# Moving part of the w_fc reload (raw rows 4 and 5) from the experts phase to the end of the time-mix phase, with the matching waits

A Trainium2 kernel in raw Bass, reviewed for correctness before it was run.

## The reference

~~~python
import numpy as np
import jax
import jax.numpy as jnp
def _softmax(x, axis=-1):
    return jax.nn.softmax(x, axis=axis)
def _gelu(x):
    return jax.nn.gelu(x, approximate=True)
def _silu(x):
    return jax.nn.silu(x)
def _sigmoid(x):
    return jax.nn.sigmoid(x)
def _layernorm(x, axis=-1, eps=1e-05):
    m = jnp.mean(x, axis=axis, keepdims=True)
    v = jnp.var(x, axis=axis, keepdims=True)
    return (x - m) / jnp.sqrt(v + eps)
def _scatter_add(tgt, idx, src, axis=0):
    return tgt.at[idx].add(src)
def _segment_sum(src, seg, n):
    return jax.ops.segment_sum(src, seg, n)
kernel_name = 'mk_decoder_preln_d1_seqx_r4_96f840'
def setup_inputs(seed: int=0):
    np.random.seed(seed)
    _w = jnp.asarray
    def _rec_inputs():
        import jax
        import jax.numpy as jnp
        _rk = jax.random.key(seed)
        x = -0.000125 + 0.9999 * jax.random.normal(jax.random.fold_in(_rk, 1), (4, 512, 512), jnp.float32)
        _lenS = 512 - jax.random.randint(jax.random.fold_in(_rk, 7), (4,), 0, max(1, 512 // 4) + 1, jnp.int32)
        _lenS2 = 512 - jax.random.randint(jax.random.fold_in(_rk, 8), (4,), 0, max(1, 512 // 4) + 1, jnp.int32)
        itok_BxS_13_99985 = jax.random.randint(jax.random.fold_in(_rk, 11), (4, 512), 13, 99986, jnp.int32)
        _ctx_2048P = jax.random.normal(jax.random.fold_in(_rk, 12), (4, 16, 512), jnp.float32)
        _ctx_2048c = jax.random.dirichlet(jax.random.fold_in(_rk, 512), 0.3 * jnp.ones((16,), jnp.float32), (4, 512))
        _ctx_2048t = jnp.einsum('bsk,bkd->bsd', _ctx_2048c, _ctx_2048P)
        _ctx_2048t = _ctx_2048t * jax.lax.rsqrt(jnp.mean(jnp.square(_ctx_2048t)) + 1e-12) * 0.953939
        ctx_2048 = 6.82029e-06 + 0.0200006 * (_ctx_2048t + 0.3 * jax.random.normal(jax.random.fold_in(_rk, 612), (4, 512, 512), jnp.float32))
        return (x, itok_BxS_13_99985, ctx_2048)
    x, itok_BxS_13_99985, ctx_2048 = _rec_inputs()
    def _L0_attn_setup():
        import jax, jax.numpy as jnp
        import numpy as np
        B, T, C, H = (4, 512, 512, 32)
        N = C // H
        N_LAYER, LAYER_ID = (24, 12)
        EPS = 1e-05 * 64
        key = jax.random.key(seed)
        ks = jax.random.split(key, 8)
        r01 = LAYER_ID / (N_LAYER - 1)
        r10 = 1.0 - LAYER_ID / N_LAYER
        ddd = np.arange(C, dtype=np.float64) / C
        maa_k = (1.0 - ddd ** r10).astype(np.float32)
        maa_v = (1.0 - (ddd ** r10 + 0.3 * r01)).astype(np.float32)
        maa_r = (1.0 - ddd ** (0.5 * r10)).astype(np.float32)
        maa_g = maa_r.copy()
        h = np.arange(H, dtype=np.float64)
        time_decay = (-6.0 + 5.0 * (h / (H - 1)) ** (0.7 + 1.3 * r01)).astype(np.float32)
        time_faaaa = (r01 * (1.0 - h / (H - 1))).astype(np.float32)
        s = C ** (-0.5)
        lin = lambda k: jax.random.normal(k, (C, C), jnp.float32) * s
        z = jnp.zeros((C,), jnp.float32)
        return dict(x=jax.random.normal(ks[0], (B, T, C), jnp.float32), Wr=lin(ks[1]), br=z, Wk=lin(ks[2]), bk=z, Wv=lin(ks[3]), bv=z, Wg=lin(ks[4]), bg=z, Wo=lin(ks[5]), bo=z, ln_g=jnp.ones((C,), jnp.float32), ln_b=z, maa_k=jnp.asarray(maa_k), maa_v=jnp.asarray(maa_v), maa_r=jnp.asarray(maa_r), maa_g=jnp.asarray(maa_g), time_decay=jnp.asarray(time_decay), time_faaaa=jnp.asarray(time_faaaa))
    _L0_attn_all = _L0_attn_setup()
    _L0_attn_in = {k: v for k, v in _L0_attn_all.items() if k in ('Wr', 'br', 'Wk', 'bk', 'Wv', 'bv', 'Wg', 'bg', 'Wo', 'bo', 'ln_g', 'ln_b', 'maa_k', 'maa_v', 'maa_r', 'maa_g', 'time_decay', 'time_faaaa')}
    del _L0_attn_all
    def _L0_xattn_setup():
        import jax, jax.numpy as jnp
        import numpy as np
        B, S, D = (4, 1024, 512)
        E = 4
        F = 2048 // E
        VOCAB = 25000
        key = jax.random.key(seed)
        k1, k2, k3, k4, k5 = jax.random.split(key, 5)
        hidden_states = jax.random.normal(k1, (B, S, D), dtype=jnp.float32)
        token_ids = jax.random.randint(k2, (B, S), 0, VOCAB, dtype=jnp.int64)
        Wg = jax.random.normal(k3, (E, F, D), dtype=jnp.float32) * 0.02
        Wu = jax.random.normal(k4, (E, F, D), dtype=jnp.float32) * 0.02
        Wd = jax.random.normal(k5, (E, D, F), dtype=jnp.float32) * 0.02
        return {'hidden_states': hidden_states, 'token_ids': token_ids, 'Wg': Wg, 'Wu': Wu, 'Wd': Wd}
    _L0_xattn_all = _L0_xattn_setup()
    _L0_xattn_in = {k: v for k, v in _L0_xattn_all.items() if k in ()}
    del _L0_xattn_all
    def _L0_ffn_setup():
        import jax, jax.numpy as jnp
        import numpy as np
        TURBO_BLOCK_SIZE = 64
        TURBO_MSE_BITS = 5
        QMAX = 2 ** (TURBO_MSE_BITS - 1) - 1
        SHRINKS = np.linspace(0.4, 1.0, 16)
        def mse_quant_dequant(w):
            O, I = w.shape
            wb = w.reshape(O, I // TURBO_BLOCK_SIZE, TURBO_BLOCK_SIZE)
            amax = jnp.max(jnp.abs(wb), axis=-1, keepdims=True)
            base = jnp.maximum(amax, 1e-08) / QMAX
            best_err = jnp.full(amax.shape, jnp.inf, dtype=w.dtype)
            best_scale = base
            for s in SHRINKS:
                scale = base * jnp.asarray(s, dtype=w.dtype)
                deq = jnp.clip(jnp.round(wb / scale), -QMAX, QMAX) * scale
                err = jnp.sum((deq - wb) ** 2, axis=-1, keepdims=True)
                upd = err < best_err
                best_err = jnp.where(upd, err, best_err)
                best_scale = jnp.where(upd, scale, best_scale)
            deq = jnp.clip(jnp.round(wb / best_scale), -QMAX, QMAX) * best_scale
            return deq.reshape(O, I)
        def turbo_linear(x, w):
            wq = w + jax.lax.stop_gradient(mse_quant_dequant(w) - w)
            return x @ wq.T
        key = jax.random.key(seed)
        k1, k2, k3 = jax.random.split(key, 3)
        dim, mlp_mult = (512, 4)
        hidden = mlp_mult * dim
        x = jax.random.normal(k1, (4, 512, dim), dtype=jnp.float32)
        w_fc = jax.random.normal(k2, (hidden, dim), dtype=jnp.float32) * 0.02
        w_proj = jax.random.normal(k3, (dim, hidden), dtype=jnp.float32) * 0.02
        return {'x': x, 'w_fc': w_fc, 'w_proj': w_proj}
    _L0_ffn_all = _L0_ffn_setup()
    _L0_ffn_in = {k: v for k, v in _L0_ffn_all.items() if k in ('w_fc', 'w_proj')}
    del _L0_ffn_all
    return {'x': x, 'itok_BxS_13_99985': itok_BxS_13_99985, 'ctx_2048': ctx_2048, 'L0_attn_Wr': _L0_attn_in['Wr'], 'L0_attn_br': _L0_attn_in['br'], 'L0_attn_Wk': _L0_attn_in['Wk'], 'L0_attn_bk': _L0_attn_in['bk'], 'L0_attn_Wv': _L0_attn_in['Wv'], 'L0_attn_bv': _L0_attn_in['bv'], 'L0_attn_Wg': _L0_attn_in['Wg'], 'L0_attn_bg': _L0_attn_in['bg'], 'L0_attn_Wo': _L0_attn_in['Wo'], 'L0_attn_bo': _L0_attn_in['bo'], 'L0_attn_ln_g': _L0_attn_in['ln_g'], 'L0_attn_ln_b': _L0_attn_in['ln_b'], 'L0_attn_maa_k': _L0_attn_in['maa_k'], 'L0_attn_maa_v': _L0_attn_in['maa_v'], 'L0_attn_maa_r': _L0_attn_in['maa_r'], 'L0_attn_maa_g': _L0_attn_in['maa_g'], 'L0_attn_time_decay': _L0_attn_in['time_decay'], 'L0_attn_time_faaaa': _L0_attn_in['time_faaaa'], 'L0_ffn_w_fc': _L0_ffn_in['w_fc'], 'L0_ffn_w_proj': _L0_ffn_in['w_proj']}
def reference(x, itok_BxS_13_99985, ctx_2048, L0_attn_Wr, L0_attn_br, L0_attn_Wk, L0_attn_bk, L0_attn_Wv, L0_attn_bv, L0_attn_Wg, L0_attn_bg, L0_attn_Wo, L0_attn_bo, L0_attn_ln_g, L0_attn_ln_b, L0_attn_maa_k, L0_attn_maa_v, L0_attn_maa_r, L0_attn_maa_g, L0_attn_time_decay, L0_attn_time_faaaa, L0_ffn_w_fc, L0_ffn_w_proj):
    import jax
    import jax.numpy as jnp
    def _L0_attn_ref(x, Wr, br, Wk, bk, Wv, bv, Wg, bg, Wo, bo, ln_g, ln_b, maa_k, maa_v, maa_r, maa_g, time_decay, time_faaaa):
        import jax, jax.numpy as jnp
        import numpy as np
        B, T, C, H = (4, 512, 512, 32)
        N = C // H
        N_LAYER, LAYER_ID = (24, 12)
        EPS = 1e-05 * 64
        Bx, Tx, Cx = x.shape
        Q = 64 if Tx % 64 == 0 else 128 if Tx % 128 == 0 else Tx
        nc = Tx // Q
        xx = jnp.pad(x, ((0, 0), (1, 0), (0, 0)))[:, :Tx] - x
        xk = x + xx * maa_k
        xv = x + xx * maa_v
        xr = x + xx * maa_r
        xg = x + xx * maa_g
        r = (xr @ Wr.T + br).reshape(Bx, Tx, H, N).transpose(0, 2, 1, 3)
        k = (xk @ Wk.T + bk).reshape(Bx, Tx, H, N).transpose(0, 2, 3, 1)
        v = (xv @ Wv.T + bv).reshape(Bx, Tx, H, N).transpose(0, 2, 1, 3)
        g = jax.nn.silu(xg @ Wg.T + bg)
        w = jnp.exp(-jnp.exp(time_decay))
        u = time_faaaa
        t = jnp.arange(Q)
        ws = (w ** Q)[None, :, None, None]
        wkv = (w[:, None] ** (Q - 1 - t))[None, :, None, :]
        wb = (w[:, None] ** t)[None, :, :, None]
        diff = t[:, None] - t[None, :]
        pw = w[:, None, None] ** jnp.maximum(diff - 1, 0)
        Wm = jnp.where(diff > 0, pw, jnp.where(diff == 0, u[:, None, None], 0.0))
        r_c = r.reshape(Bx, H, nc, Q, N).transpose(2, 0, 1, 3, 4)
        k_c = k.reshape(Bx, H, N, nc, Q).transpose(3, 0, 1, 2, 4)
        v_c = v.reshape(Bx, H, nc, Q, N).transpose(2, 0, 1, 3, 4)
        def step(state, chunk):
            rr, kk, vv = chunk
            att = rr @ kk * Wm
            y = att @ vv + rr @ state * wb
            state = ws * state + kk * wkv @ vv
            return (state, y)
        state0 = jnp.zeros((Bx, H, N, N), x.dtype)
        _, ys = jax.lax.scan(step, state0, (r_c, k_c, v_c))
        y = ys.transpose(1, 2, 0, 3, 4).reshape(Bx, H, Tx, N)
        y = y.transpose(0, 2, 1, 3).reshape(Bx, Tx, Cx)
        z = y.reshape(Bx * Tx, H, N)
        mu = z.mean(-1, keepdims=True)
        var = z.var(-1, keepdims=True)
        zn = ((z - mu) * jax.lax.rsqrt(var + EPS)).reshape(Bx, Tx, Cx)
        y = (zn * ln_g + ln_b) * g
        return y @ Wo.T + bo
    def _L0_xattn_ref(hidden_states, token_ids, Wg, Wu, Wd):
        import jax, jax.numpy as jnp
        import numpy as np
        B, S, D = (4, 1024, 512)
        E = 4
        F = 2048 // E
        VOCAB = 25000
        tokens_per_expert = VOCAB // E
        tid = jnp.clip(token_ids, 0, VOCAB - 1)
        expert_ids = jnp.minimum(tid // tokens_per_expert, E - 1)
        out = jnp.zeros_like(hidden_states)
        for e in range(E):
            g = jax.nn.silu(jnp.einsum('bsd,fd->bsf', hidden_states, Wg[e]))
            u = jnp.einsum('bsd,fd->bsf', hidden_states, Wu[e])
            y = jnp.einsum('bsf,df->bsd', g * u, Wd[e])
            out = jnp.where((expert_ids == e)[..., None], y, out)
        return out
    def _L0_ffn_ref(x, w_fc, w_proj):
        import jax, jax.numpy as jnp
        import numpy as np
        TURBO_BLOCK_SIZE = 64
        TURBO_MSE_BITS = 5
        QMAX = 2 ** (TURBO_MSE_BITS - 1) - 1
        SHRINKS = np.linspace(0.4, 1.0, 16)
        def mse_quant_dequant(w):
            O, I = w.shape
            wb = w.reshape(O, I // TURBO_BLOCK_SIZE, TURBO_BLOCK_SIZE)
            amax = jnp.max(jnp.abs(wb), axis=-1, keepdims=True)
            base = jnp.maximum(amax, 1e-08) / QMAX
            best_err = jnp.full(amax.shape, jnp.inf, dtype=w.dtype)
            best_scale = base
            for s in SHRINKS:
                scale = base * jnp.asarray(s, dtype=w.dtype)
                deq = jnp.clip(jnp.round(wb / scale), -QMAX, QMAX) * scale
                err = jnp.sum((deq - wb) ** 2, axis=-1, keepdims=True)
                upd = err < best_err
                best_err = jnp.where(upd, err, best_err)
                best_scale = jnp.where(upd, scale, best_scale)
            deq = jnp.clip(jnp.round(wb / best_scale), -QMAX, QMAX) * best_scale
            return deq.reshape(O, I)
        def turbo_linear(x, w):
            wq = w + jax.lax.stop_gradient(mse_quant_dequant(w) - w)
            return x @ wq.T
        h = jnp.maximum(turbo_linear(x, w_fc), 0.0)
        return turbo_linear(h * h, w_proj)
    x = x + _L0_attn_ref(_layernorm(x, axis=-1), L0_attn_Wr, L0_attn_br, L0_attn_Wk, L0_attn_bk, L0_attn_Wv, L0_attn_bv, L0_attn_Wg, L0_attn_bg, L0_attn_Wo, L0_attn_bo, L0_attn_ln_g, L0_attn_ln_b, L0_attn_maa_k, L0_attn_maa_v, L0_attn_maa_r, L0_attn_maa_g, L0_attn_time_decay, L0_attn_time_faaaa)
    x = x + _L0_xattn_ref(_layernorm(x, axis=-1), itok_BxS_13_99985, ctx_2048, ctx_2048, ctx_2048)
    x = x + _L0_ffn_ref(_layernorm(x, axis=-1), L0_ffn_w_fc, L0_ffn_w_proj)
    return x
_drawn_inputs = setup_inputs
def setup_inputs(seed=0):
    import zlib
    import numpy as np
    out = dict(_drawn_inputs(seed))
    spreads = {'L0_attn_br': (0.0, 0.1),
     'L0_attn_bk': (0.0, 0.1),
     'L0_attn_bv': (0.0, 0.1),
     'L0_attn_bg': (0.0, 0.1),
     'L0_attn_bo': (0.0, 0.1),
     'L0_attn_ln_g': (1.0, 0.2),
     'L0_attn_ln_b': (0.0, 0.3)}
    factors = {'L0_attn_time_faaaa': 3.886}
    for name, (base, spread) in spreads.items():
        noise = np.random.default_rng([zlib.crc32(name.encode()), seed]).standard_normal(out[name].shape)
        drawn = base * np.exp(spread * noise) if base else spread * noise
        out[name] = jnp.asarray(drawn.astype(out[name].dtype))
    for name, factor in factors.items():
        out[name] = (out[name] * factor).astype(out[name].dtype)
    return out
~~~

## The kernel before

This version passed the check below.

Parts that the change does not touch are left out, as marked.

~~~python
import math
from contextlib import ExitStack
import numpy as np
import concourse.bass as bass
from concourse import mybir
F32 = mybir.dt.float32
F32R = mybir.dt.float32r
I32 = mybir.dt.int32
I8 = mybir.dt.int8
U32 = mybir.dt.uint32
ALU = mybir.AluOpType
ACT = mybir.ActivationFunctionType
X = mybir.AxisListType.X
ds = bass.ds
P = 128
B, T, C = 4, 512, 512
H, N = 32, 16
Q = 64
NCH = T // Q
G = C // P
TT = T // P
NT = B * TT
E = 4
VOCAB = 25000
SLOT_TILES = NT + E
HID = 2048
HC = HID // P
LN_EPS = 1e-5
GN_EPS = 1e-5 * 64
MAGIC = 12582912.0
QMAX = 15
BLK = 64
SHRINKS = np.linspace(0.4, 1.0, 16).astype(np.float32)[10:]
NS = len(SHRINKS)
QW = 1024
ROW_AT = 640
ROW_EX = HID - 2 * ROW_AT
RAW_BYTES = 16 * 512 * 4
TINY = 1e-8
BIG_LAM = 1e30
# ... lines 41 to 44 left out
def allocate(nc, ctx):
    k = Shared()
    def sb(name, shape, dt=F32):
        return ctx.enter_context(nc.sbuf_tensor(name, [P, *shape], dt))
# ... lines 49 to 58 left out
    k.W = [ctx.enter_context(nc.psum_tensor(f"work{i}", [P, 512], F32)) for i in range(4)]
    k.A = [ctx.enter_context(nc.psum_tensor(f"scores{i}", [P, 512], F32)) for i in range(4)]
    def dram(name, shape, dt=F32):
        return nc.dram_tensor(name, shape, dt).ap()
# ... lines 63 to 69 left out
def allocate_time_mix(nc, ctx, k):
    def sb(name, shape, dt=F32):
        return ctx.enter_context(nc.sbuf_tensor(name, [P, *shape], dt))
# ... lines 73 to 77 left out
class Area:
    def __init__(self, nc, at, size):
        self.nc, self.at, self.end = nc, at, at + size
    def place(self, name, shape, dt=F32, p=P):
        t = self.nc.alloc_sbuf_tensor_at(name, [p, *shape], dt, offset=self.at)
        self.at += -(-math.prod(shape) * (1 if dt == I8 else 4) // 32) * 32
        assert self.at <= self.end, name
        return t
VEC_NAMES = ["br", "bk", "bv", "bg", "ln_g", "ln_b", "maa_r", "maa_k", "maa_v", "maa_g"]
BR, BK, BV, BG, LNG, LNB, MAA = 0, 1, 2, 3, 4, 5, 6
class QuantSignals:
    def __init__(self, nc, ctx):
        def sem(kind):
            return ctx.enter_context(nc.semaphore("q_" + kind))
# ... lines 92 to 95 left out
class Quant:
    D, ERR, Y, DEQ, PICK, STORED = 2, 2, 2, 1, 12, 16
# ... lines 98 to 120 left out
    def out(self, n):
        return self.y[:] if self.y_of is None else self.y_of(n)
    def magnitudes(self, j):
        return self.a[j % len(self.a)][:]
# ... lines 125 to 214 left out
PROJ_NEXT = [("q_base", 2), ("ln",), ("tr",), ("xt",), ("xx",), ("mix", 4), ("mix", 5), ("q_mag", 2)]
PROJ_FIRST = [("ln",), ("tr",), ("xt",), ("xx",), ("weights",), ("mix", 4), ("mix", 5), ("q_base", 2), ("q_mag", 2)]
PROJ_STEPS = [
# ... lines 218 to 225 left out
PROJ_LAST = [x for x in PROJ_STEPS if x not in PROJ_NEXT and x not in (("q_round", 1), ("q_deq", 1))]
PROJ_LAST.insert(PROJ_LAST.index(("evac", 0, 1)) + 1, ("wo",))
LAST_TILE = 2 * B - 1
WT_BYTES, X_BYTES, SETUP_BYTES, KEEP_BYTES = 4 * G * C * 4, 24608, 22016, 10752
TM_BYTES = WT_BYTES + X_BYTES + SETUP_BYTES + KEEP_BYTES
def front(nc, ctx, block, k, q, a, wo, zone_at, tm_at, first_loads, proj_done, mixed, out_stored, wt_done):
    if True:
        def sem(name):
            return ctx.enter_context(nc.semaphore(name))
# ... lines 235 to 289 left out
        N_CONST = 21
        WO = 4 * G
# ... lines 292 to 392 left out
        def _(act):
            s = nc.scalar
            def weight_copies(lo, hi):
                for u in range(lo, hi):
                    w, ic = divmod(u, G)
                    dst = wo if w == 4 else wt[w]
                    act.wait_ge(wt_filled, u + 1)
                    s.activation(dst[:, ic, :], k.W[u % 4][:], ACT.Copy).then_inc(wt_done, 1)
            def steps(b, script):
                for step, *arg in script:
# ... lines 403 to 418 left out
                    elif step == "evac":
                        m, half = arg
                        for oc in (2 * half, 2 * half + 1):
                            act.wait_ge(proj_filled, 16 * b + 4 * m + oc + 1 + 16)
                            act.wait_ge(out_stored[oc], 16 * (4 * b + m + 1))
                            s.activation(out[oc][:], (k.W, k.A)[m % 2][oc][:], ACT.Silu if m == 3 else ACT.Identity,
                                         bias=k.bv_c[:, oc:oc + 1] if m == 2 else k.cols[:, m, oc:oc + 1]).then_inc(proj_done, 1)
            for i, name in enumerate(VEC_NAMES):
                act.dma_start(vecs[G * i:G * i + G, :], a[name].rearrange("(g p) -> g p", p=P)).then_inc(vecs_in, 16)
# ... lines 428 to 447 left out
        def _(dve):
# ... lines 449 to 454 left out
            def steps(b, script):
                for step, *arg in script:
# ... lines 457 to 483 left out
                    elif step == "mix":
                        m = arg[0]
                        M = 4 * b + m
# ... lines 487 to 555 left out
        def _(pe):
            t = nc.tensor
            def weight_transposes(lo, hi):
                for u in range(lo, hi):
# ... lines 560 to 564 left out
                    for oc in range(G):
                        if w == 2:
                            m = t.matmul(k.W[u % 4][:, P * oc:P * oc + P], w_nat[w][:, oc, P * ic:P * ic + P],
                                         centre[:], start=True, stop=True)
                        else:
                            m = t.transpose(k.W[u % 4][:, P * oc:P * oc + P], w_nat[w][:, oc, P * ic:P * ic + P], k.ident[:])
                    m.then_inc(wt_filled, 1)
# ... lines 572 to 627 left out
SP_ORDER = order("""
    ld_rkv0+ ld_t0+ ld_g1 ld_g2 ld_rkv1+ ld_c ld_x ld_rkv2+ st_t0 ld_g3 ld_t1+ ld_rkv3+ st_t1 ld_g0+ st_x tail+
""")
POOL_ORDER = order("""
    rw0+ tail+ tobase0+ xbias grid1 rw1+ tobase1+ rw2+ deq1 grid0+ rw3+ scat left deq0+
""")
ACT_ORDER = order("""
# ... lines 635 to 639 left out
DVE_ORDER = order("""
# ... lines 641 to 646 left out
PE_ORDER = order("""
# ... lines 648 to 650 left out
EARLIER = 64
def time_mix(nc, k, signals, a, wo, raw, raw_at, raw_in, zone_hi, zone_lo, zone_at, tm_at, at_hi, at_lo, fc_in, scattered):
    ctx = ExitStack()
    with ctx:
# ... lines 655 to 663 left out
        def sem(name):
            return ctx.enter_context(nc.semaphore("at_" + name))
# ... lines 666 to 688 left out
        stat_step, var_ln, rstd_ready, h_ready, slots_now = sem("stat_step"), sem("var_ln"), sem("rstd_ready"), sem("h_ready"), sem("slots_now")
        turned, at_hi_ready, at_lo_ready = sem("turned"), sem("at_hi_ready"), sem("at_lo_ready")
        rows_left = sem("rows_left")
        x_v = a["x"].rearrange("b (t p) c -> b p t c", p=P)
        x1_v = k.x1.rearrange("(b t p) c -> b p t c", b=B, p=P)
        w_v = a["w_proj"].rearrange("(i p) x -> i p x", p=P)
        deq_v = k.proj_deq.rearrange("(i p) x -> i p x", p=P)
        fc_v = k.fc_deq.rearrange("(i u p) d -> i p u d", u=4, p=P)
        fc_rows = k.fc_deq.rearrange("(n p r) i -> n p (r i)", p=P, r=2)
        N0 = 2 * B
        proj_done, mixed, wt_done = sem("proj_done"), sem("mixed"), sem("wt_done")
        out_stored = [sem(f"out_stored{i}") for i in range(G)]
        block = ctx.enter_context(nc.Block())
        def last(body):
            return isinstance(body, int) and body == B - 1
        def at_place(t, u):
            return t[:, 4 * (u // 4):4 * (u // 4) + 4, P * (u % 4):P * (u % 4) + P]
        def four(bank):
            return bank[:].rearrange("p (c n) -> p c n", c=4)
        def done(eng, s, n):
            eng.wait_ge(s, n + EARLIER)
        def bank_of(kind, g, x=0):
            return k.W[ring[(kind, g, x)] % 4]
        def program(eng, script, step):
            for kind, i, ahead in script:
                if ahead:
                    step(-1, 0, kind, i)
            with eng.Fori(0, B - 1) as b:
                for kind, i, ahead in script:
                    step(b, b + 1 if ahead else b, kind, i)
            for kind, i, ahead in script:
                if not ahead:
                    step(B - 1, B - 1, kind, i)
        def load_unit(sp, b, g):
            for m in (1, 2, 0):
                sp.dma_start(rkv[g % 2][:, m, :], k.rkvg[m, ds(b, 1), g].rearrange("o p t -> p (o t)")).then_inc(loaded[g % 2], 16)
        def load_gate(sp, b, g):
            sp.dma_start(gate[g % 2][:], k.rkvg[3, ds(b, 1), g].rearrange("o p t -> p (o t)")).then_inc(gate_in[g % 2], 16)
        def load_search(sp, b, j):
            q.load(sp, w_v[ds(b, 1), :, ROW_AT * j:ROW_AT * j + ROW_AT].rearrange("o p x -> p (o x)"), N0 + 2 * b + j, j)
        def first_loads(sp):
            for i in range(G):
                sp.wait_ge(out_stored[i], 16 * (4 + 1))
            load_unit(sp, 0, 0)
            load_unit(sp, 0, 1)
            for g in range(2):
                if ("ld_g", [g], 1) in SP_ORDER:
                    load_gate(sp, 0, g)
            sp.wait_ge(mixed, 16 * B + 16)
            load_search(sp, 0, 0)
        bo_in, zeroed = front(nc, ctx, block, k, q_front, a, wo, zone_at, tm_at, first_loads, proj_done, mixed, out_stored, wt_done)
        @block.sync
        def _(sp):
            def step(body, b, kind, i):
                g = i[0] if i else 0
                U, p = 4 * b + g, g % 2
                if isinstance(body, int) and body < 0 and (kind in ("ld_rkv", "ld_g") and g < 2 or kind == "ld_t" and g < 1):
                    return
                if kind == "ld_rkv":
                    done(sp, kbd_ready, 2 * U - 2)
                    done(sp, vbd_ready, 2 * U - 2)
                    sp.sem_inc(passed, 1)
                    done(sp, rw_ready, U - 1)
                    done(sp, scores_filled, 4 * U - 4)
                    sp.sem_inc(passed, 1)
                    load_unit(sp, b, g)
                elif kind == "ld_g":
                    done(sp, gated, U - 1)
                    load_gate(sp, b, g)
                elif kind == "ld_t":
                    load_search(sp, b, g)
                elif kind == "tail":
                    if isinstance(body, int) and body < 0:
                        for i in range(G):
                            sp.wait_ge(out_stored[i], 16 * (4 * B + 1))
                        sp.wait_ge(bo_in, 16)
                        sp.wait_ge(zeroed, 16 * B)
                        q_front.store(sp, fc_rows[LAST_TILE], LAST_TILE)
                elif kind == "st_t":
                    q.store(sp, deq_v[ds(b, 1), :, ROW_AT * g:ROW_AT * g + ROW_AT].rearrange("o p x -> p (o x)"), N0 + 2 * b + g)
                elif kind == "ld_c":
                    sp.wait_ge(q.stored, 16 * N0 + q.STORED)
                    sp.dma_start(raw(4 * b, 4), a["ctx"][ds(b, 1)].rearrange("o (f p) d -> p (o f) d", p=P)).then_inc(raw_in, 16)
                elif kind == "ld_x":
                    done(sp, h_ready, 4 * b)
                    done(sp, x1_stored, 16 * b)
                    sp.sem_inc(passed, 1)
                    sp.dma_start(xb[:], x_v[ds(b, 1)].rearrange("o p t c -> p (o t) c")).then_inc(x_loaded, 16)
                elif kind == "st_x":
                    done(sp, x1_ready, 4 * b + 4)
                    sp.sem_inc(passed, 1)
                    sp.dma_start(x1_v[ds(b, 1)].rearrange("o p t c -> p (o t) c"), xb[:]).then_inc(x1_stored, 16)
            sp.sem_inc(x1_stored, EARLIER)
            sp.wait_ge(proj_done, 16 * B + 8)
            program(sp, SP_ORDER, step)
            sp.wait_ge(turned, 4)
            sp.dma_start(raw(0, 4), fc_v[0]).then_inc(fc_in[0], 16)
            done(sp, x1_stored, 16 * B)
            sp.wait_ge(q.stored, 16 * 4 * B + q.STORED)
        @block.gpsimd
        def _(pool):
            g_ = nc.gpsimd
            def step(body, b, kind, i):
                g = i[0] if i else 0
                U, p = 4 * b + g, g % 2
                n = N0 + 2 * b + g
                if kind == "rw":
                    pool.wait_ge(loaded[p], 48 * (2 * b + g // 2 + 1))
                    done(pool, y_filled, U - 1)
                    g_.tensor_tensor(rw[p][:].rearrange("p (c t) -> p c t", t=Q), rkv[p][:, 0, :].rearrange("p (c t) -> p c t", t=Q),
                                     bc(k.wb[:, g:g + 1, :], NCH, Q), ALU.mult).then_inc(rw_ready, 1)
                elif kind == "tobase":
                    q.to_base(pool, n, i[0])
                elif kind == "grid":
                    q.to_grid(pool, n, i[0])
                elif kind == "deq":
                    q.from_grid(pool, n)
                elif kind == "xbias":
                    pool.wait_ge(x_loaded, 16 * b + 16)
                    g_.tensor_tensor(xb[:], xb[:], k.bo[:].unsqueeze(1).to_broadcast([P, TT, C]), ALU.add).then_inc(xb_ready, 1)
                elif kind == "scat":
                    g_.tensor_copy(slot_now[:], k.slot[:, ds(4 * b, 4)]).then_inc(slots_now, 1)
                    pool.wait_ge(slots_now, 5 * b + 1)
                    for t in range(TT):
                        done(pool, h_ready, 4 * b + t + 1)
                        if t:
                            pool.wait_ge(slots_now, 5 * b + t + 1)
                        g_.tensor_tensor(pause_p[:], k.eps[:, 0:1], k.eps[:, 0:1], ALU.mult).then_inc(slots_now, 1)
                        g_.indirect_dma_start(k.h_sorted[:, :], bass.IndirectOffsetOnAxis(slot_now[:, t:t + 1], 0),
                                              h[:, t, :], None).then_inc(scattered, 16)
                elif kind == "tail":
                    if isinstance(body, int) and body < 0:
                        q_front.from_grid(pool, LAST_TILE)
                elif kind == "left" and not last(body):
                    pool.wait_ge(scattered, 64 * b + 64)
                    pool.sem_inc(rows_left, 1)
            pool.sem_inc(rows_left, EARLIER)
            pool.sem_inc(rw_ready, EARLIER)
            program(pool, POOL_ORDER, step)
        @block.scalar
        def _(act):
            s = nc.scalar
            for x in (kbd_ready, vbd_ready, vn_ready, u_ready, yc_ready, sq_ready, gvar_ln, grstd):
                act.sem_inc(x, EARLIER)
            s.preload_act_table_set("natural_log_exp_and_others")
            def step(body, b, kind, i):
                g = i[0] if i else 0
                U, p = 4 * b + g, g % 2
                n = N0 + 2 * b + g
                if kind == "turn":
                    if last(body):
                        u = i[0]
                        done(act, y_filled, 4 * B)
                        act.wait_ge(turned, u + 1)
                        s.activation(at_place(at_hi, u), four(k.A[u % 4]), ACT.Copy).then_inc(at_hi_ready, 1)
                elif kind == "mag":
                    q.magnitude(act, n, g)
                elif kind == "pos":
                    q.position(act, n, g, i[1])
                elif kind == "sqr":
                    q.square(act, n, i[1])
                elif kind == "kbd":
                    act.wait_ge(loaded[p], 48 * (2 * b + g // 2 + 1))
                    done(act, scores_filled, 4 * U - 4)
                    done(act, kn_filled, 2 * U - 2)
                    for par in range(2):
                        s.activation(kbd[p][:, :, par, :], rkv[p][:, 1, :].rearrange("p (c t) -> p c t", t=Q), ACT.Copy,
                                     scale=k.par[:, par:par + 1]).then_inc(kbd_ready, 1)
                elif kind == "vbd":
                    act.wait_ge(loaded[p], 48 * (2 * b + g // 2 + 1))
                    done(act, vn_filled, 2 * U - 2)
                    for par in range(2):
                        s.activation(vbd[p][:, :, par, :], rkv[p][:, 2, :].rearrange("p (c t) -> p c t", t=Q), ACT.Copy,
                                     scale=k.par[:, par:par + 1]).then_inc(vbd_ready, 1)
                elif kind == "vn":
                    done(act, y_filled, U - 1)
                    for x in range(2):
                        done(act, vn_filled, 2 * U + x + 1)
                        s.activation(vn[p][:, 4 * x:4 * x + 4, :], bank_of("vn", g, x)[:].rearrange("p (c n) -> p c n", c=4),
                                     ACT.Copy).then_inc(vn_ready, 1)
                elif kind == "uT":
                    done(act, u_filled, U + 1)
                    done(act, scanned, U)
                    s.activation(uT[:].rearrange("p n c -> p c n"),
# ... lines 873 to 900 left out
        def _(dve):
# ... lines 902 to 908 left out
            def step(body, b, kind, i):
                g = i[0] if i else 0
                U, p = 4 * b + g, g % 2
                n = N0 + 2 * b + g
# ... lines 913 to 987 left out
        def _(pe):
# ... lines 989 to 991 left out
            def released(b, kind, g, x):
                V = 4 * b + g
# ... lines 994 to 1010 left out
            def step(body, b, kind, i):
                g = i[0] if i else 0
                U, p = 4 * b + g, g % 2
                if kind == "kT":
# ... lines 1015 to 1066 left out
                elif kind == "turn":
                    if last(body):
                        u = i[0]
                        pe.wait_ge(raw_in, 16 * E)
                        if u < 4:
                            done(pe, attm_ready, 16 * B)
                        else:
                            pe.wait_ge(at_lo_ready, u - 3)
                        for j in range(4):
                            m = t_.transpose(k.A[u % 4][:, P * j:P * j + P], raw(u, 1)[:, 0, P * j:P * j + P], k.ident[:])
                        m.then_inc(turned, 1)
                elif kind == "wo":
                    t = i[0]
                    done(pe, gated, 4 * b + 4)
                    w = bank(body, "wo", 0, t)
                    tok = slice(P * t, P * t + P)
                    for g in range(G):
                        m = t_.matmul(w[:], yg[:, g, tok], wo[:, g, :], start=(g == 0), stop=(g == G - 1))
                    m.then_inc(wo_filled, 1)
            pe.wait_ge(proj_done, 16 * B + 8)
            program(pe, PE_ORDER, step)
def work_bank_uses():
    uses = []
    for kind, i, ahead in PE_ORDER:
        if kind in ("kT", "vT"):
            uses += [({"kT": "kn", "vT": "vn"}[kind], i[0], x, ahead) for x in range(2)]
        elif kind in ("u", "y", "var"):
            uses.append((kind, i[0], 0, ahead))
        elif kind == "wo":
            uses.append((kind, 0, i[0], ahead))
    assert len(uses) % 4 == 0
    return uses
bank_uses = work_bank_uses()
ring = {u[:3]: i for i, u in enumerate(bank_uses)}
USED_TILES = NT + E - 1
SEARCH_PERIOD = 8
SEARCH_DVE = order("""
    base0 gap gap err0 gap err1 gap sums0 err2 gap sums1 err3 gap sums2 err4 gap sums3 err5 gap sums4 gap sums5 pick gap gap round
""")
SEARCH_ACT = order("""
    gap mag pos0 gap pos1 gap sqr0 pos2 gap sqr1 pos3 gap sqr2 pos4 gap sqr3 pos5 gap sqr4 gap sqr5
""")
def search_steps(script, gap):
    out = []
    for n in reversed(range(B)):
        at = SEARCH_PERIOD * n
        for kind, i, _ in script:
            if kind == "gap":
                at += 1
            elif at == gap:
                out.append((kind, n, i[0] if i else 0))
    return out
def experts(nc, k, at_hi, at_lo, fc_hi, fc_lo, raw, raw_t, w_proj, signals, fc_in, pj_in, scattered):
    ctx = ExitStack()
    with ctx:
        def two(name, shape, dt=F32):
            return [ctx.enter_context(nc.sbuf_tensor(f"{name}{i}", [P, *shape], dt)) for i in range(2)]
        def sem(name):
            return ctx.enter_context(nc.semaphore("ex_" + name))
        N0 = 4 * B
        hn, gu, yo = two("ex_h", [C]), two("ex_gu", [C]), two("ex_y", [C])
        hh, hl, gh, gl = two("ex_hT_hi", [4, P], F32R), two("ex_hT_lo", [4, P], F32R), two("ex_guT_hi", [4, P], F32R), two("ex_guT_lo", [4, P], F32R)
        loaded, stored = [sem(f"loaded{i}") for i in range(2)], [sem(f"stored{i}") for i in range(2)]
        fc_filled, fc_hi_ready, fc_lo_ready = sem("fc_filled"), sem("fc_hi_ready"), sem("fc_lo_ready")
        hT_filled, hT_hi, hT_lo, p_filled, silu_ready, gu_ready = sem("hT_filled"), sem("hT_hi"), sem("hT_lo"), sem("p_filled"), sem("silu_ready"), sem("gu_ready")
        guT_filled, guT_hi, guT_lo, y_filled, y_ready = sem("guT_filled"), sem("guT_hi"), sem("guT_lo"), sem("y_filled"), sem("y_ready")
        hT_bank, p_bank, guT_bank, y_bank, fc_bank = k.W[0:2], k.W[2:4], k.A[0:2], k.A[2], k.A[3]
        def sb(name, shape, dt=F32):
            return ctx.enter_context(nc.sbuf_tensor(name, [P, *shape], dt))
        q = Quant(nc, sb, k, signals, "e", ROW_EX, 1,
                  lambda n: raw_t[:, 4 * (n - N0):4 * (n - N0) + 4].rearrange("p u x -> p (u x)")[:, 2 * ROW_AT:].rearrange("p (b e) -> p b e", e=BLK))
        w_v = w_proj.rearrange("(i p) x -> i p x", p=P)
        EARLY = 6
        early_banks = [k.A[3], k.A[2], k.A[1], k.A[0], k.W[3], k.W[2]]
        h_v = k.h_sorted.rearrange("(t p) d -> t p d", p=P)
        y_v = k.y_sorted.rearrange("(t p) d -> t p d", p=P)
        pj_v = k.proj_deq.rearrange("(i p) x -> i p x", p=P)
        tiles = range(USED_TILES)
        def four(ap):
            return ap[:].rearrange("p (c n) -> p c n", c=4)
        def bank_of_fc(n):
            return early_banks[n] if n < EARLY else fc_bank
        def fc_place(t, n):
            return t[:, :, P * n:P * n + P]
        block = ctx.enter_context(nc.Block())
        @block.sync
        def _(sp):
            def load_search(n):
                q.load(sp, w_v[n, :, 2 * ROW_AT:], N0 + n, n % 2)
            fc_v = k.fc_deq.rearrange("(i u p) d -> i p u d", u=4, p=P)
            sp.wait_ge(scattered, 64 * B)
            for n in range(2):
                sp.dma_start(hn[n][:], h_v[n]).then_inc(loaded[n], 16)
            load_search(0)
            for i in range(1, 4):
                for u in range(4):
                    sp.dma_start(raw(4 * i + u, 1), fc_v[i, :, u:u + 1]).then_inc(fc_in[i], 16)
                if i == 1:
                    load_search(1)
            def load_pj(i):
                sp.wait_ge(fc_filled, 4 * i + 4)
                sp.dma_start(raw(4 * i, 4).rearrange("p u x -> p (u x)")[:, 0:2 * ROW_AT], pj_v[i, :, 0:2 * ROW_AT]).then_inc(pj_in[i], 16)
            for n in tiles:
                if n + 2 < USED_TILES:
                    sp.wait_ge(hT_filled, n + 1)
                    sp.dma_start(hn[n % 2][:], h_v[n + 2]).then_inc(loaded[n % 2], 16)
                if n:
                    sp.wait_ge(y_ready, n)
                    sp.dma_start(y_v[n - 1], yo[(n - 1) % 2][:]).then_inc(stored[(n - 1) % 2], 16)
                if n == 2:
                    load_pj(0)
                    load_pj(1)
                elif n in (6, 10):
                    load_search(2 + n // 10)
                    load_pj(2 + n // 10)
            n = USED_TILES
            sp.wait_ge(y_ready, n)
            sp.dma_start(y_v[n - 1], yo[(n - 1) % 2][:]).then_inc(stored[(n - 1) % 2], 16)
            for s in range(2):
                sp.wait_ge(stored[s], 16 * ((n + 1 - s) // 2))
        @block.gpsimd
        def _(pool):
            q.to_base(pool, N0, 0)
            for n in range(B):
                if n + 1 < B:
                    q.to_base(pool, N0 + n + 1, (n + 1) % 2)
                pool.wait_ge(fc_filled, 4 * n + 4)
                q.to_grid(pool, N0 + n, n % 2)
                q.from_grid(pool, N0 + n)
        @block.tensor
        def _(pe):
            t = nc.tensor
            def transposed(done, bank, src):
                for j in range(4):
                    m = t.transpose(bank[:, P * j:P * j + P], src[:, P * j:P * j + P], k.ident[:])
                m.then_inc(done, 1)
            def product(done, bank, lh, ll, n):
                e = pe.value_load(k.expert[0:1, n:n + 1], min_val=0, max_val=E - 1)
                for c in range(4):
                    wh = at_hi[:, ds(4 * e + c, 1), :].rearrange("p o f -> p (o f)")
                    wl = at_lo[:, ds(4 * e + c, 1), :].rearrange("p o f -> p (o f)")
                    t.matmul(bank[:], lh[:, c, :], wh, start=(c == 0), stop=False)
                    t.matmul(bank[:], lh[:, c, :], wl, start=False, stop=False)
                    m = t.matmul(bank[:], ll[:, c, :], wh, start=False, stop=(c == 3))
                m.then_inc(done, 1)
            def h_transposed(n):
                pe.wait_ge(loaded[n % 2], 16 * (n // 2 + 1))
                if n >= 2:
                    pe.wait_ge(hT_lo, n - 1)
                transposed(hT_filled, hT_bank[n % 2], hn[n % 2])
            def second(n):
                pe.wait_ge(guT_hi, n + 1)
                pe.wait_ge(guT_lo, n + 1)
                if n:
                    pe.wait_ge(y_ready, n)
                product(y_filled, y_bank, gh[n % 2], gl[n % 2], n)
            def matrix_transposed(n):
                pe.wait_ge(fc_in[n // 4], 16 if n < 4 else 64)
                if n >= EARLY:
                    pe.wait_ge(fc_lo_ready, n)
                transposed(fc_filled, bank_of_fc(n), raw(n, 1)[:, 0])
            for n in range(EARLY):
                matrix_transposed(n)
            h_transposed(0)
            for n in tiles:
                pe.wait_ge(hT_hi, n + 1)
                pe.wait_ge(hT_lo, n + 1)
                if n == 0:
                    pe.wait_ge(fc_lo_ready, EARLY)
                if n >= 2:
                    pe.wait_ge(gu_ready, n - 1)
                product(p_filled, p_bank[n % 2], hh[n % 2], hl[n % 2], n)
                if n + 1 < USED_TILES:
                    h_transposed(n + 1)
                if n + EARLY < 16:
                    matrix_transposed(n + EARLY)
                if n:
                    second(n - 1)
                pe.wait_ge(gu_ready, n + 1)
                if n >= 2:
                    pe.wait_ge(guT_lo, n - 1)
                transposed(guT_filled, guT_bank[n % 2], gu[n % 2])
            second(USED_TILES - 1)
        @block.scalar
        def _(act):
            a_ = nc.scalar
            def h_hi(n):
                act.wait_ge(hT_filled, n + 1)
                if n >= 2:
                    act.wait_ge(p_filled, n - 1)
                a_.activation(hh[n % 2][:], four(hT_bank[n % 2]), ACT.Copy).then_inc(hT_hi, 1)
            def y_out(n):
                act.wait_ge(y_filled, n + 1)
                if n >= 2:
                    act.wait_ge(stored[n % 2], 16 * (n // 2))
                a_.activation(yo[n % 2][:], y_bank[:], ACT.Copy).then_inc(y_ready, 1)
            a_.preload_act_table_set("silu_and_others")
            def search(gap):
                for kind, n, s in search_steps(SEARCH_ACT, gap):
                    if kind == "mag":
                        q.magnitude(act, N0 + n, n % 2)
                    elif kind == "pos":
                        q.position(act, N0 + n, n % 2, s)
                    elif kind == "sqr":
                        q.square(act, N0 + n, s)
            def matrix_hi(n):
                act.wait_ge(fc_filled, n + 1)
                a_.activation(fc_place(fc_hi, n), four(bank_of_fc(n)), ACT.Copy).then_inc(fc_hi_ready, 1)
            for n in range(EARLY):
                matrix_hi(n)
            h_hi(0)
            for n in tiles:
                act.wait_ge(p_filled, n + 1)
                if n >= 2:
                    act.wait_ge(guT_filled, n - 1)
                a_.activation(gu[n % 2][:], p_bank[n % 2][:], ACT.Silu).then_inc(silu_ready, 1)
                if n + 1 < USED_TILES:
                    h_hi(n + 1)
                if n + EARLY < 16:
                    matrix_hi(n + EARLY)
                search(2 * n)
                if n:
                    y_out(n - 1)
                act.wait_ge(guT_filled, n + 1)
                if n >= 2:
                    act.wait_ge(y_filled, n - 1)
                a_.activation(gh[n % 2][:], four(guT_bank[n % 2]), ACT.Copy).then_inc(guT_hi, 1)
                search(2 * n + 1)
            y_out(USED_TILES - 1)
        @block.vector
        def _(dve):
            v = nc.vector
            def h_lo(n):
                dve.wait_ge(hT_hi, n + 1)
                if n >= 2:
                    dve.wait_ge(p_filled, n - 1)
                v.tensor_tensor(hl[n % 2][:], four(hT_bank[n % 2]), hh[n % 2][:].bitcast(F32), ALU.subtract).then_inc(hT_lo, 1)
            def matrix_lo(n):
                dve.wait_ge(fc_hi_ready, n + 1)
                v.tensor_tensor(fc_place(fc_lo, n), four(bank_of_fc(n)), fc_place(fc_hi, n).bitcast(F32), ALU.subtract).then_inc(fc_lo_ready, 1)
            def search(gap):
                for kind, n, s in search_steps(SEARCH_DVE, gap):
                    if kind == "base":
                        q.base_scale(dve, N0 + n, n % 2, 2 * B + n // 2 + 1)
# ... lines 1311 to 1316 left out
                    elif kind == "round":
                        q.round_clip(dve, N0 + n)
            for n in range(EARLY):
                matrix_lo(n)
            h_lo(0)
            for n in tiles:
                dve.wait_ge(silu_ready, n + 1)
                v.tensor_tensor(gu[n % 2][:], p_bank[n % 2][:], gu[n % 2][:], ALU.mult).then_inc(gu_ready, 1)
                if n + 1 < USED_TILES:
                    h_lo(n + 1)
                if n + EARLY < 16:
                    matrix_lo(n + EARLY)
                search(2 * n)
                dve.wait_ge(guT_hi, n + 1)
# ... lines 1331 to 1334 left out
FB = 512
FT = FB // P
NBLK = B * T // FB
LAG = 2
def ffn(nc, k, out, fc_hi, fc_lo, pj_hi, pj_lo, raw_t, raw_at, pj_in):
    ctx = ExitStack()
    with ctx:
        def sb(name, shape, dt=F32):
            return ctx.enter_context(nc.sbuf_tensor("ff_" + name, [P, *shape], dt))
        def sem(name):
            return ctx.enter_context(nc.semaphore("ff_" + name))
# ... lines 1346 to 1365 left out
        def hT_bank(n, t):
            return k.A[t] if n == 0 else tr_bank[t % 2]
        def pt_place(t, n):
            i, u = n // 4, n % 4
            return t[:, 4 * u:4 * u + 4, P * i:P * i + P]
        LN_AT, TR_AT = 3, 9
        STEPS = NBLK * HC
# ... lines 1373 to 1560 left out
def decoder_block(nc, a, out):
    with ExitStack() as ctx:
        k = allocate(nc, ctx)
        raw_in = ctx.enter_context(nc.semaphore("raw_in"))
        fc_in, pj_in = ([ctx.enter_context(nc.semaphore(f"{n}{i}")) for i in range(4)] for n in ("fc_in", "pj_in"))
        scattered = ctx.enter_context(nc.semaphore("scattered"))
        raw_t = ctx.enter_context(nc.sbuf_tensor("raw", [P, 16, 512], F32, side="right"))
        raw_at = nc.sbuf_top
        zone = ExitStack()
        zone_hi, zone_lo = (zone.enter_context(nc.sbuf_tensor(n, [P, 16 * 512], F32, side="right")) for n in ("zone_hi", "zone_lo"))
# ... lines 1571 to 1573 left out
        signals = QuantSignals(nc, ctx)
        def raw(n, count):
            return raw_t[:, n:n + count] if isinstance(n, int) else raw_t[:, ds(n, count)]
        with ExitStack() as part:
            allocate_time_mix(nc, part, k)
            wo = part.enter_context(nc.sbuf_tensor("wo", [P, G, C], F32))
            part.enter_context(nc.sbuf_tensor("time_mix_area", [P, TM_BYTES // 4], F32, side="right"))
            time_mix(nc, k, signals, a, wo, raw, raw_at, raw_in, zone_hi, zone_lo, zone_at, nc.sbuf_top, at_hi, at_lo, fc_in, scattered)
        with ExitStack() as part:
            fc_hi, fc_lo = (part.enter_context(nc.sbuf_tensor(n, [P, 4, HID], F32R)) for n in ("fc_hi", "fc_lo"))
            with zone:
                experts(nc, k, at_hi, at_lo, fc_hi, fc_lo, raw, raw_t, a["w_proj"], signals, fc_in, pj_in, scattered)
            pj_hi, pj_lo = (part.enter_context(nc.sbuf_tensor(n, [P, HC, C], F32R)) for n in ("pj_hi", "pj_lo"))
            ffn(nc, k, out, fc_hi, fc_lo, pj_hi, pj_lo, raw_t, raw_at, pj_in)
_NAMES = {"x": "x", "tok": "itok_BxS_13_99985", "ctx": "ctx_2048", "w_fc": "L0_ffn_w_fc", "w_proj": "L0_ffn_w_proj"}
_NAMES |= {n: "L0_attn_" + n for n in ("Wr", "Wk", "Wv", "Wg", "Wo", "bo", "time_decay", "time_faaaa", *VEC_NAMES)}
def kernel(**inputs):
# ... lines 1591 to 1596 left out
    for short, name in _NAMES.items():
        x = _np.ascontiguousarray(inputs[name])
        arrays[f"in_{short}"] = x
        args[short] = nc.dram_tensor(f"in_{short}", x.shape, _mybir.dt.from_np(x.dtype), kind="ExternalInput").ap()
    out = nc.dram_tensor("out", (B, T, C), _mybir.dt.float32, kind="ExternalOutput").ap()
# ... lines 1602 to 1605 left out
~~~

## The change

The experts phase starts by transposing six blocks of the dequantized w_fc, yet only the first four were loaded before that phase began. The change also fetches blocks 4 and 5 at the end of the time-mix sync program, once the context rows in those slots of `raw` have been transposed. The experts phase then loads only blocks 6 and 7 of that group. The early transposes wait for the two prefetched blocks, and later ones for the whole group.

~~~diff
--- before.py
+++ after.py
@@ -782,8 +782,11 @@
             sp.wait_ge(proj_done, 16 * B + 8)
             program(sp, SP_ORDER, step)
             sp.wait_ge(turned, 4)
             sp.dma_start(raw(0, 4), fc_v[0]).then_inc(fc_in[0], 16)
+            sp.wait_ge(turned, 8)
+            for u in range(2):
+                sp.dma_start(raw(4 + u, 1), fc_v[1, :, u:u + 1]).then_inc(fc_in[1], 16)
             done(sp, x1_stored, 16 * B)
             sp.wait_ge(q.stored, 16 * 4 * B + q.STORED)
         @block.gpsimd
         def _(pool):
@@ -1158,9 +1161,9 @@
             for n in range(2):
                 sp.dma_start(hn[n][:], h_v[n]).then_inc(loaded[n], 16)
             load_search(0)
             for i in range(1, 4):
-                for u in range(4):
+                for u in range(2 if i == 1 else 0, 4):
                     sp.dma_start(raw(4 * i + u, 1), fc_v[i, :, u:u + 1]).then_inc(fc_in[i], 16)
                 if i == 1:
                     load_search(1)
             def load_pj(i):
@@ -1220,9 +1223,9 @@
                 if n:
                     pe.wait_ge(y_ready, n)
                 product(y_filled, y_bank, gh[n % 2], gl[n % 2], n)
             def matrix_transposed(n):
-                pe.wait_ge(fc_in[n // 4], 16 if n < 4 else 64)
+                pe.wait_ge(fc_in[n // 4], 16 if n < 4 else 32 if n < EARLY else 64)
                 if n >= EARLY:
                     pe.wait_ge(fc_lo_ready, n)
                 transposed(fc_filled, bank_of_fc(n), raw(n, 1)[:, 0])
             for n in range(EARLY):
~~~

## The check

The check is the build for the chip, then a run in the instruction-level simulator with its race detector on. The run must end, and the outputs must be finite and agree with the reference within bounds. The ways it can end:

A. it passes
B. a data race: two accesses to the same memory (SBUF, PSUM or DRAM) that nothing orders, a PSUM bank conflict among them
C. a semaphore race: a wait that different increments can meet, or an increment or clear that is not ordered with a wait and can change what the wait sees
D. deadlock or hang: instructions wait on each other for ever, whether the build finds the cycle, the simulator stops, or the run times out
E. NaN or inf turns up in an output or on the way
F. wrong values: finite, but they differ from the reference by more than the check allows
G. a read of memory that was never written or still holds another tile's data, or an access out of bounds
H. the build refuses the kernel: no space, an operand or instruction that the hardware rules do not allow, or a check of the builder such as low-precision accumulation
I. the chip stops the program with an error

## The review, before the run

**Overwriting raw rows 4 and 5.** These rows hold context until the PE "turn" steps read them. Step u reads `raw(u, 1)` and its last transpose increments `turned`. ACT's `act.wait_ge(turned, u + 1)` confirms that the steps run in ascending u. `sp.wait_ge(turned, 8)` therefore covers the reads of rows 4 to 7, and only rows 4 and 5 are overwritten. Safe.

**Source in DRAM.** `fc_v[1]` is rows 512 to 1023 of `fc_deq`, written by the front's quantizer stores. SP has already passed `sp.wait_ge(q.stored, 16 * N0 + q.STORED)` in `ld_c`. The existing `fc_v[0]` load relies on the same order. Safe.

**Shapes and coverage.** `raw(4 + u, 1)` and `fc_v[1, :, u:u + 1]` are both [128, 1, 512], the form the experts phase already used. `range(2 if i == 1 else 0, 4)` parses as `range((2 if i == 1 else 0), 4)`, so group 1 is covered once as 0, 1 and then 2, 3. Values are unchanged if the ordering holds.

**Progress.** SP now waits for eight turns instead of four. Turns need `raw_in`, `attm_ready`, `at_hi_ready` and `at_lo_ready`. All SP loads behind these were issued before the new wait, so no cycle appears. `fc_in[1]` still totals 4 × 16 = 64, so waits for 32 and 64 can both be met.

**Later users of raw.** The `load_pj` DMAs and `to_grid` still wait on `fc_filled` 4i + 4. The PE increments it in order, so these are unchanged.

**The semaphore fc_in[1].** This deserves the least trust. Before, every reader of groups 1 to 3 waited for 64, the full sum of four DMAs, so completion order could not matter. Now n = 4 and n = 5 wait for 32 of 64: `16 if n < 4 else 32 if n < EARLY else 64`. The 32 is meant to come from blocks 4 and 5, but blocks 6 and 7 add 16 each to the same semaphore.

For the wait to be sound, one of two things must hold. Blocks 4 and 5 must have completed before SP issues block 6, or block 6 must be issued after the PE passes its wait. After the two prefetches SP waits only on `x1_stored` and `q.stored`. In experts it waits on `scattered`, issues the `hn` loads and `load_search(0)`, and then starts blocks 6 and 7. None of the SP waits shown after the prefetch names `fc_in[1]`. No wait on `fc_filled` or another PE signal holds the later loads behind the PE's wait either.

A block boundary does not close this. It lines up the engines' programs, but SP's DMAs cross it: the code already consumes the `fc_in[0]` load in the next phase.

Sharing the SP queue does not close it either. The Trainium skill's "DMA: Bandwidth & Descriptors" says completion is not FIFO per issuing engine, and warns that transfers in flight on one semaphore can fill each other's count. Concretely, block 4 (+16) and early increments of blocks 5 and 6 can give 32 while block 5 is still landing. `matrix_transposed(5)` may then read old context from `raw(5, 1)`. Partial increments from all four can also sum to 32.

The rest of the kernel avoids this shape. `load_unit` issues K first, yet `kbd` waits for all 48. `hn`, `gate` and `rkv` use one semaphore per slot, and `raw_in` is waited for at its full 64. No partial wait over concurrent DMAs is visible elsewhere.

In the simulator's timing the prefetches probably land early, so values may come out right. The race detector should still object to the wait itself. It would pass only if same-queue completions count as ordered, or if block exit drains DMAs. A separate semaphore for the two prefetched blocks, or an SP wait for `fc_in[1]` at 32 before block 6, would fix it.

Chances: A 17%, B 5%, C 73%, D 1%, E 0.5%, F 1%, G 1%, H 1%, I 0.5%.

Forecast: C

## The result

The version failed with a semaphore race.

~~~text
SemaphoreRace: SP (I-5402) increments semaphore 102:fc_in1 from 32 to 48 and is not ordered after PE (I-5557)'s wait for it >= 32, which can be met by SP (I-2255) (incremented it to 16), SP (I-2256) (incremented it to 32) and also by SP (I-2256) (incremented it to 32) and this update: on hardware the wait may pass after either.
~~~

## The repair

A later version passed the same check. Against the failing version:

~~~diff
--- before.py
+++ after.py
@@ -779,19 +779,19 @@
                     sp.sem_inc(passed, 1)
                     sp.dma_start(x1_v[ds(b, 1)].rearrange("o p t c -> p (o t) c"), xb[:]).then_inc(x1_stored, 16)
             sp.sem_inc(x1_stored, EARLIER)
             sp.wait_ge(proj_done, 16 * B + 8)
             program(sp, SP_ORDER, step)
             sp.wait_ge(turned, 4)
             sp.dma_start(raw(0, 4), fc_v[0]).then_inc(fc_in[0], 16)
             sp.wait_ge(turned, 8)
             for u in range(2):
-                sp.dma_start(raw(4 + u, 1), fc_v[1, :, u:u + 1]).then_inc(fc_in[1], 16)
+                sp.dma_start(raw(4 + u, 1), fc_v[1, :, u:u + 1]).then_inc(fc_in[0], 16)
             done(sp, x1_stored, 16 * B)
             sp.wait_ge(q.stored, 16 * 4 * B + q.STORED)
         @block.gpsimd
         def _(pool):
             g_ = nc.gpsimd
             def step(body, b, kind, i):
                 g = i[0] if i else 0
                 U, p = 4 * b + g, g % 2
                 n = N0 + 2 * b + g
@@ -1218,19 +1218,19 @@
                     pe.wait_ge(hT_lo, n - 1)
                 transposed(hT_filled, hT_bank[n % 2], hn[n % 2])
             def second(n):
                 pe.wait_ge(guT_hi, n + 1)
                 pe.wait_ge(guT_lo, n + 1)
                 if n:
                     pe.wait_ge(y_ready, n)
                 product(y_filled, y_bank, gh[n % 2], gl[n % 2], n)
             def matrix_transposed(n):
-                pe.wait_ge(fc_in[n // 4], 16 if n < 4 else 32 if n < EARLY else 64)
+                pe.wait_ge(fc_in[0 if n < EARLY else n // 4], 48 if n < EARLY else 32 if n < 8 else 64)
                 if n >= EARLY:
                     pe.wait_ge(fc_lo_ready, n)
                 transposed(fc_filled, bank_of_fc(n), raw(n, 1)[:, 0])
             for n in range(EARLY):
                 matrix_transposed(n)
             h_transposed(0)
             for n in tiles:
                 pe.wait_ge(hT_hi, n + 1)
                 pe.wait_ge(hT_lo, n + 1)
~~~

## Which parts matter

Each of these was run through the same check:

- only the part of the repair at lines 788 to 788 (from `sp.dma_start(raw(4 + u, 1), fc_v[1, :, u:u + 1]).then_inc(fc_in[1], 16`) of the failing version: failed with a semaphore race ("SemaphoreRace: PE (I-5537) waits for semaphore $101 fc_in0 >= 16, which can be met by SP (I-2253) (incremented it to 16) and also by SP (I-2256) (incremented it to 48): on hardware the wait may pass after either.")
- only the part of the repair at lines 1227 to 1227 (from `pe.wait_ge(fc_in[n // 4], 16 if n < 4 else 32 if n < EARLY else 64)`) of the failing version: deadlocked ("DeadlockException: Deadlock detected! / simulate(): machine quiescent with 62 timeline(s) still parked — deadlock: /   core 0 I-5415: parked on SemWait { wait: SyncWait { sync_type: semaphore, id: 210, ant_name: Some("ex_hT_filled"), wait_mode: sem_ge_imm, wait_value: Some(1), wait_reg: None }, receive_overhead_ns: 0 }")

## Why

**The fault.** After the change, four DMAs add 16 each to `fc_in[1]`. Blocks 4 and 5 are loaded at the end of the time-mix phase:

`sp.dma_start(raw(4 + u, 1), fc_v[1, :, u:u + 1]).then_inc(fc_in[1], 16)`

Blocks 6 and 7 are loaded by the experts loop with `range(2 if i == 1 else 0, 4)`. The reader no longer waits for the whole sum:

`pe.wait_ge(fc_in[n // 4], 16 if n < 4 else 32 if n < EARLY else 64)`

For n = 4 and n = 5 the PE waits for 32 out of a possible 64. The value 32 says that two loads' worth of increments have arrived. It does not say which loads they came from.

**How the message arises.** I-2255 and I-2256 are the two prefetches, since the tool gives them counts 16 and 32. I-5402 takes the count from 32 to 48, so it is the third load on this semaphore, block 6. The tool lists two ways to meet the wait: I-2255 with I-2256, which is intended, or I-2256 with I-5402. In the second, counting whole loads as the tool does, 16 + 16 = 32 while block 4 has not landed. `raw(4, 1)` may then still hold context, and the PE would transpose it as part of w_fc.

Nothing orders block 6 after the PE's wait. Between the prefetch and block 6, the SP waits shown are for `x1_stored`, `q.stored` and `scattered`. None waits for `fc_in[1]`, and none waits for a signal that the PE sends after passing. The end of the time-mix block, which lies between the two loads, did not count as an order either.

**Why the version before passed this point.** All four loads fed `fc_in[1]` then too, but every reader of that group waited for 64. Only all four together reach that.

**The repair.** It has two lines, and the part runs show that both are needed.

- Line 788 moves the two prefetches to `fc_in[0]`. Alone it fails with another semaphore race: the old wait of 16 on `fc_in[0]` can be met by I-2253, the `raw(0, 4)` load, or by I-2256, a prefetch. It would also leave `fc_in[1]` with a total of 32, so the wait for 64 at n = 6 could never be met; the race was reported first, so that hang was not seen.
- Line 1227 changes the waits. Alone it deadlocks. In code order, the PE stands at the first `matrix_transposed`, needing 48 on `fc_in[0]`, which only ever gets 16. The `hT_filled` increment of `h_transposed(0)` comes after that loop. The parked I-5415 waits for `ex_hT_filled` >= 1 and so waits for the PE. The PE waits for a count that no instruction supplies, so this is a starved wait rather than a cycle.

Together the sums close. `fc_in[0]` gets 16 + 16 + 16 = 48, and n = 0 to 5 wait for 48. `fc_in[1]` gets 32 from blocks 6 and 7, and n = 6 and 7 wait for 32. Groups 2 and 3 still total 64 and are waited for at 64. Every `fc_in` wait shown is again the full sum of its semaphore, so the fault is cured and not merely hidden. The price is that n = 0 to 3 now also wait for blocks 4 and 5.

The prefetch itself, `sp.wait_ge(turned, 8)` and the shortened `range` stay as they were and are not part of the fault.

**Not settled.** The counts in the message (16, 32, then 48) say that in the simulated run both prefetches had added their increments before block 6 did, so the report is of a missing order, not of a stale read that was seen. An SP wait for `fc_in[1]` >= 32 before block 6 is issued should also give the order (not run).

## On a chip

It could do harm: the PE could transpose stale context bytes from `raw` as w_fc and give wrong FFN results without an error. This rests on the Trainium skill's "DMA: Bandwidth & Descriptors", which says completion is not FIFO per issuing engine and reports stale reads on trn2 when DMAs in flight shared a semaphore. That page also says that each SDMA engine taking part in a DMA adds its own 1, so partial increments from the four loads could sum to 32 before any block is whole. How often it would strike here is not shown; the prefetches have the remaining SP waits of the time-mix phase in which to land.

## The review in hindsight

The review was right, in letter and in cause. The deciding step was to compare the new wait with the total of the semaphore ("Now n = 4 and n = 5 wait for 32 of 64") and then to ask what holds block 6 back. It listed the SP waits after the prefetch and found that "None of the SP waits shown after the prefetch names `fc_in[1]`".

It also refused two comforts, the block boundary and the shared SP queue, with evidence from the code and the skill. The result confirms that neither counted as an order in this check.

Its example pairs block 4 with block 6 while block 5 is landing; the tool names the mirror case, block 5 with block 6 while block 4 is out. The reason is the same, so this is no flaw. The repair differs in form from the separate semaphore it proposed: it puts the prefetches on `fc_in[0]` and waits for that semaphore's full 48.

## What to carry to other kernels

When a change splits a group of DMAs that share a semaphore so that some readers wait for part of the total, list every increment that can be in flight at that wait. A partial count does not say which loads have landed, nor, on a chip, that any of them has landed whole, and neither one issuing queue nor unrelated waits in between ordered the completions here. Check whether each wait is the full sum of its semaphore and, where it is not, whether some wait holds the later DMA back until the earlier count has been met. When moving an increment to another semaphore, add up the totals of both again, because moving only the increment raced and changing only the wait deadlocked.
